# A change to a kernel

A Trainium2 kernel in Tile for eight cores. Each change is traced through the code before it is run; then its result is given, and at the end why.

## The inputs

From the reference program:

~~~python
kernel_name = 'mk_prb_d2_jaxref_r4_b24995'
~~~

The reference program's inputs, by name, type and shape, before any split over the cores:

~~~text
L0_attn_x: bfloat16 [8, 1024, 256]
L0_attn_A: bfloat16 [256, 16, 16]
L0_attn_Bm: bfloat16 [256, 16]
L0_attn_Cm: bfloat16 [256, 16]
L0_attn_Dm: bfloat16 [256]
L0_attn_ln_w: bfloat16 [256]
L0_attn_ln_b: bfloat16 [256]
L0_attn_W_out: bfloat16 [256, 256]
L0_attn_b_out: bfloat16 [256]
L0_ffn_router_weight: bfloat16 [8, 256]
L0_ffn_correction_bias: bfloat16 [8]
L0_ffn_w_gate: bfloat16 [8, 256, 128]
L0_ffn_w_up: bfloat16 [8, 256, 128]
L0_ffn_w_down: bfloat16 [8, 128, 256]
L0_ffn_sw_gate: bfloat16 [256, 128]
L0_ffn_sw_up: bfloat16 [256, 128]
L0_ffn_sw_down: bfloat16 [128, 256]
L1_attn_w_qkv: bfloat16 [768, 256]
L1_attn_w_o: bfloat16 [256, 256]
L1_ffn_wg: bfloat16 [256, 8]
L1_ffn_w1: bfloat16 [8, 256, 1024]
L1_ffn_b1: bfloat16 [8, 1024]
L1_ffn_w2: bfloat16 [8, 1024, 256]
L1_ffn_b2: bfloat16 [8, 256]
~~~

## The kernel

This version passes the check below. Parts that the changes do not touch are left out, as marked.

~~~python
import numpy as np
import ml_dtypes
import concourse.bass as bass
from concourse import mybir
from concourse.libnrt import PhysicalAddress
from concourse.replica_groups import get_dma_mask_from_physical, logical_to_physical_core_id
from concourse.kernels.custom_comms.mesh import tile_mesh_allgather_device, tile_mesh_alltoall_device
F32 = mybir.dt.float32
F16 = mybir.dt.float16
BF = mybir.dt.bfloat16
I32 = mybir.dt.int32
OP = mybir.AluOpType
AF = mybir.ActivationFunctionType
AX = mybir.AxisListType
CORES = ("core_a", "core_b", "hbm")
ALL = [list(range(8))]
CAP = 192
HC = CAP // 2
ROUNDS = -(-(512 - CAP) // CAP)
EXTRA = ROUNDS * CAP
BASE = 8 * EXTRA
def input_shard_spec():
    return {
        "L0_attn_x": (CORES, None, None),
        "L0_attn_A": (CORES, None, None),
        "L0_attn_Bm": (CORES, None),
        "L0_attn_Cm": (CORES, None),
        "L0_attn_Dm": (CORES,),
    }
def kernel(tc, ins, outs):
    nc = tc.nc
    out = outs[0]
    sb = tc.tile_pool(name="sb", bufs=1)
    wk = tc.tile_pool(name="wk", bufs=2)
    ps = tc.tile_pool(name="ps", bufs=2, space=bass.MemoryType.PSUM)
    dr = tc.tile_pool(name="dr", bufs=1, space=bass.MemoryType.DRAM)
    with sb as sb, wk as wk, ps as ps, dr as dr:
        body(tc, nc, ins, out, sb, wk, ps, dr)
def body(tc, nc, ins, out, sb, wk, ps, dr):
    V, S, G, T = nc.vector, nc.scalar, nc.gpsimd, nc.tensor
    dma = nc.sync.dma_start
    def PS(tag, dt=F32, n=512):
        return ps.tile([128, n], dt, tag=tag, name="p_" + tag, bufs={"mm": 4, "tr": 2, "ac": 2}[tag])
    def small(shape, nm, dt=F32):
        return sb.tile(shape, dt, name=nm)
    def step(g, n=1):
        for _ in range(n):
            if next(g, "end") == "end":
                return False
        return True
    def run(g):
        for _ in g:
            pass
    man = tc.manual_schedule()
    man.__enter__()
    x_sb = sb.tile([128, 8, 256], BF, name="x_sb", tag="x_sb")
    xv = ins["L0_attn_x"][0].rearrange("(t p) d -> p t d", p=128)
    Ah = sb.tile([128, 4, 16], BF, name="Ah")
# ... lines 59 to 63 left out
    chs = sb.tile([128, 264], F16, name="chs")
    S.dma_start(out=chs[:], in_=nc.inline_tensor(ch16, name="cst_h")[:, :])
    dma(out=x_sb[:, 0:4], in_=xv[:, 0:4])
    idh = chs[:, 0:128]
    mask8 = chs[:, 128:136]
    triu = chs[:, 136:264]
    idb = sb.tile([128, 128], BF, name="idb")
    dma(out=idb[:], in_=nc.inline_tensor(np.eye(128).astype(ml_dtypes.bfloat16), name="cst_b")[:, :])
    bc = sb.tile([8, 128], BF, name="bc")
# ... lines 73 to 75 left out
    rw_n = sb.tile([8, 256], BF, name="rw_n")
# ... lines 77 to 83 left out
    cf = sb.tile([128, 40], F32, name="cf")
# ... lines 85 to 90 left out
    cb_b = sb.tile([128, 8], BF, name="cb_b")
    dma(out=cb_b[:], in_=ins["L0_ffn_correction_bias"][:].unsqueeze(0).to_broadcast([128, 8]))
    Dh = sb.tile([1, 32], BF, name="Dh")
    dma(out=Dh[:], in_=ins["L0_attn_Dm"][:].unsqueeze(0))
    e127 = sb.tile([1, 128], F16, name="e127")
    dma(out=e127[:], in_=nc.inline_tensor((np.arange(128) == 127).astype(np.float16)[None, :], name="cst_e")[:, :])
    wg_sb = sb.tile([128, 9, 2, 128], BF, name="wg_sb", tag="wg")
    wu_sb = sb.tile([128, 9, 2, 128], BF, name="wu_sb", tag="wu")
    wd_sb = sb.tile([128, 9, 256], BF, name="wd_sb")
# ... lines 100 to 105 left out
    wo_n = sb.tile([128, 2, 256], BF, name="wo_n")
    dma(out=wo_n[:], in_=ins["L0_attn_W_out"].rearrange("(k p) i -> p k i", p=128))
    lnb_n = sb.tile([4, 128], BF, name="lnb_n")
    dma(out=lnb_n[0:2, :], in_=ins["L0_attn_ln_w"].rearrange("(k p) -> k p", p=128))
    dma(out=lnb_n[2:4, :], in_=ins["L0_attn_ln_b"].rearrange("(k p) -> k p", p=128))
    bo = sb.tile([1, 256], BF, name="bo")
    dma(out=bo[:], in_=ins["L0_attn_b_out"][:].unsqueeze(0))
    wgt = sb.tile([128, 2, 8], BF, name="wgt")
    dma(out=wgt[:], in_=ins["L1_ffn_wg"].rearrange("(k p) e -> p k e", p=128))
    wv_n = sb.tile([128, 2, 256], BF, name="wv_n")
    dma(out=wv_n[:], in_=ins["L1_attn_w_qkv"][512:768, :].rearrange("(k p) d -> p k d", p=128))
    wo1_n = sb.tile([128, 2, 256], BF, name="wo1_n")
    dma(out=wo1_n[:], in_=ins["L1_attn_w_o"].rearrange("(k p) f -> p k f", p=128))
    b12_n = sb.tile([80, 128], BF, name="b12_n")
    dma(out=b12_n[0:64, :], in_=ins["L1_ffn_b1"].rearrange("e (k p) -> (e k) p", p=128))
    dma(out=b12_n[64:80, :], in_=ins["L1_ffn_b2"].rearrange("e (k p) -> (e k) p", p=128))
    iota = sb.tile([128, CAP], F16, name="iota")
    dma(out=iota[:], in_=nc.inline_tensor(np.tile(np.arange(CAP, dtype=np.float16), (128, 1)), name="cst_i")[:, :])
    b2l = sb.tile([1, 2, 256], BF, name="b2l")
# ... lines 125 to 131 left out
    mhalf = sb.tile([128, 8], F32, name="mhalf")
# ... lines 133 to 135 left out
    Vt = sb.tile([128, 4, 8, 128], F16, name="Vt", tag="Vt")
    V.memset(Vt[:, 0], 0.0)
    G.memset(Vt[:, 1:4], 0.0)
    def rstd(mv, rs, nm, n):
        ve = small([128, n], "ve" + nm)
        V.tensor_scalar(ve[:], mv[:, :, 1], 1e-5, None, OP.add)
        G.tensor_tensor(rs[:], ve[:], mhalf[:, 0:n], OP.pow)
    def stats(src, tiles, st, mv):
        for t in tiles:
            V.bn_stats(st[:, t, :], src(t))
            V.bn_aggr(mv[:, t, :], st[:, t, :])
# ... lines 147 to 149 left out
    LA = wk.tile([128, 4, 128], F16, name="LA", tag="LA")
    LT = wk.tile([128, 4, 128], F16, name="LT", tag="LT")
# ... lines 152 to 154 left out
    def stat0(t):
        V.bn_stats(st0[:, t, :], x_sb[:, t, :])
        V.bn_aggr(mv0[:, t, :], st0[:, t, :])
    def pow0(h):
        ve = small([128, 4], f"ve0{h}")
        V.tensor_scalar(ve[:], mv0[:, 4 * h:4 * h + 4, 1], 1e-5, None, OP.add)
        G.tensor_tensor(rs0[:, 4 * h:4 * h + 4], ve[:], mhalf[:, 0:4], OP.pow)
    stat0(0)
    stat0(1)
    onesb = sb.tile([128, 128], BF, name="onesb")
    G.memset(onesb[:], 1.0)
    zk = sb.tile([128, 32], BF, name="zk")
    G.memset(zk[:], 0.0)
    kd = dr.tile([256, 32], BF, name="kd")
    dma(out=kd[128:256, :], in_=zk[:])
    ones_h = sb.tile([128, 128], F16, name="ones_h")
    G.memset(ones_h[:], 1.0)
    Vk = sb.tile([128, 4, 128], F16, name="Vk")
    Wk = sb.tile([128, 4, 128], F16, name="Wk")
    bct = small([128, 8], "bct")
    Cbd = sb.tile([128, 4, 8], F16, name="Cbd")
    xTr = sb.tile([128, 2, 1024], BF, name="xTr", tag="xTr")
    rwT = sb.tile([128, 2, 8], BF, name="rwT")
    def raw_T(t):
        pt = PS("tr", BF, 1024)
        for j in range(2):
            for k in range(2):
                T.transpose(pt[:, (2 * k + j) * 128:(2 * k + j + 1) * 128], x_sb[:, t + j, k::2], idb[:])
        S.activation(xTr[:, :, t * 128:(t + 2) * 128], pt[:, 0:512].rearrange("p (k q) -> p k q", k=2), AF.Copy)
    for q in range(2):
        pt = PS("tr", F16, 1024)
        for g in range(2):
            T.transpose(pt[:, g * 128:(g + 1) * 128], LA[:, 2 * q + g, :], idh)
        S.activation(LT[:, 2 * q:2 * q + 2].rearrange("p g m -> p (g m)"), pt[:, 0:256], AF.Copy)
    pt = PS("tr", BF, 1024)
    T.transpose(pt[:, 0:8], bc[:], idb[0:8, 0:8])
# ... lines 191 to 196 left out
    def kstep(p):
        LA, LT = pw["LA"], pw["LT"]
        nLA = wk.tile([128, 4, 128], F16, name="LA", tag="LA")
        nLT = wk.tile([128, 4, 128], F16, name="LT", tag="LT")
        for q in range(2):
# ... lines 202 to 207 left out
            if p < 64:
                V.tensor_copy(nLA[:, 2 * q:2 * q + 2].rearrange("p g m -> p (g m)"), pa[:, 0:256])
            S.activation(nLT[:, 2 * q:2 * q + 2].rearrange("p g m -> p (g m)"), pa[:, 256:512], AF.Copy)
        pv = PS("ac")
        for g in range(4):
# ... lines 213 to 215 left out
        V.tensor_copy(Vk[:, :, 128 - 2 * p:128 - p], pv[:, 0:4 * p].rearrange("p (g m) -> p g m", g=4))
        S.activation(Wk[:, :, p:2 * p], pv[:, 256:256 + 4 * p].rearrange("p (g m) -> p g m", g=4), AF.Copy)
        pw["LA64"] = LA
        pw["LA"], pw["LT"] = nLA, nLT
    xs = sb.tile([128, 8, 8, 32], F16, name="xs", tag="xs")
    xh = sb.tile([128, 8, 256], F16, name="xh", tag="xh")
    def mk_xs(t):
        V.tensor_scalar(xs[:, :, t, :], x_sb[:, t, :].rearrange("p (s d) -> p s d", s=8), mv0[:, t, 0:1], rs0[:, t:t + 1], OP.subtract, OP.mult)
    def mk_xh(t):
        G.tensor_copy(xh[:, t, :].rearrange("p (s d) -> p s d", s=8), xs[:, :, t, :])
    xT = sb.tile([128, 2, 1024], F16, name="xT")
    def mk_xT(t):
        pt = PS("tr", F16, 1024)
        for j in range(2):
            for k in range(2):
                T.transpose(pt[:, (2 * k + j) * 128:(2 * k + j + 1) * 128], xh[:, t + j, k::2], idh)
        S.activation(xT[:, :, t * 128:(t + 2) * 128], pt[:, 0:512].rearrange("p (k q) -> p k q", k=2), AF.Copy)
    kstep(1)
    stat0(3)
# ... lines 235 to 249 left out
    xr = sb.tile([128, 8, 8, 32], F16, name="xr", tag="xr")
# ... lines 251 to 277 left out
    def router0():
# ... lines 279 to 294 left out
        sc = sb.tile([128, 8, 8], F32, name="sc")
        S.activation(sc[:], lgm[:], AF.Tanh, scale=0.5)
        V.tensor_scalar(sc[:], sc[:], 0.5, 0.5, OP.mult, OP.add)
        cbf = sb.tile([128, 8], F32, name="cbf")
# ... lines 299 to 342 left out
        comb = sb.tile([128, 8, 8], F16, name="comb")
# ... lines 344 to 346 left out
    act = sb.tile([128, 9, 1024], F16, name="act", tag="act")
    def ffn0(h):
        hs = slice(h * 512, (h + 1) * 512)
        for e in (8, 0, 1, 2, 3, 4, 5, 6, 7):
# ... lines 351 to 354 left out
            sg = wk.tile([128, 512], F16, name="sg", tag="sg")
# ... lines 356 to 361 left out
    def actmul(h, e):
        hs = slice(h * 512, (h + 1) * 512)
        (G if e in (3, 7) else V).tensor_tensor(act[:, e, hs], act[:, e, hs], cB[h][0][:, e, :], OP.mult)
    r0 = router0()
    f0 = ffn0(0)
# ... lines 367 to 373 left out
    kr = sb.tile([128, 32], BF, name="kr")
    V.tensor_copy(kr[:], pk[:, 0:32])
    dma(out=kd[0:128, :], in_=kr[:])
    Tp = sb.tile([128, 128, 32], BF, name="Tp", tag="Tp")
    kd_ap = kd[:, :]
    dma(out=Tp[:], in_=bass.AP(kd_ap.tensor, kd_ap.offset, [[32, 128], [32, 128], [1, 32]]))
    for q in range(2):
        pt = PS("tr", F16, 1024)
        for i in range(2):
            T.transpose(pt[:, i * 128:(i + 1) * 128], Vk[:, 2 * q + i, :], idh)
        for i in range(2):
            diag = bass.AP(Vt[:].tensor, Vt[:, 2 * q + i, 0, 0:1].offset, [list(Vt[:].ap[0]), [144, 8], [1, 16]])
            S.activation(diag, pt[:, i * 128:(i + 1) * 128].rearrange("p (a b) -> p a b", a=8), AF.Copy)
    Wt = sb.tile([128, 4, 128], F16, name="Wt")
    V.tensor_copy(Wt[:, :, 1:128], Wk[:, :, 127:0:-1])
# ... lines 389 to 392 left out
    Wbd = sb.tile([128, 8, 4, 128], F16, name="Wbd", tag="Wbd")
    def mk_Wbd(c, act_=False):
        if act_:
            S.activation(Wbd[:, c].rearrange("p g t -> p (g t)"), Wt[:].rearrange("p g t -> p (g t)"), AF.Copy, scale=mask8f[:, c:c + 1])
        else:
            V.tensor_scalar(Wbd[:, c], Wt[:], mask8f[:, c:c + 1], None, OP.mult)
    raw_T(0)
# ... lines 400 to 402 left out
    Ssb = sb.tile([128, 4, 8, 8], F32, name="Ssb")
# ... lines 404 to 408 left out
    H = sb.tile([128, 4, 8, 8], F16, name="H")
    G.memset(H[:, :, :, 0:1], 0.0)
    V.tensor_copy(H[:, :, :, 1], Ssb[:, :, :, 0])
    pr = PS("tr", BF, 1024)
    for k in range(2):
        T.transpose(pr[:, k * 8:k * 8 + 8], rw_n[:, k::2], idb[0:8, 0:8])
    for c in range(1, 7):
        ph = PS("ac")
        for g in range(4):
            T.matmul(ph[:, g * 8:(g + 1) * 8], L128[:, g], H[:, g, :, c], start=True, stop=True, skip_group_check=True)
        V.tensor_tensor(H[:, :, :, c + 1], ph[:, 0:32].rearrange("p (g b) -> p g b", g=4), Ssb[:, :, :, c], OP.add)
        if c == 1:
            V.tensor_copy(rwT[:].rearrange("p k e -> p (k e)"), pr[:, 0:16])
        if c < 3:
            raw_T(2 * c + 2)
            mk_Wbd(c + 3)
        elif c < 5:
            mk_xT(2 * c - 4)
            mk_Wbd(c + 3)
        else:
            step(r0, 3)
            step(f0, 1)
    woT = sb.tile([128, 2, 256], BF, name="woT")
    wo1T = sb.tile([128, 2, 256], BF, name="wo1T")
    PT = sb.tile([128, 2, 256], F32, name="PT")
    lnf = small([128, 4], "lnf")
    b1T = small([128, 80], "b1T")
    boh = sb.tile([1, 256], F16, name="boh")
    ys = sb.tile([128, 8, 8, 32], F16, name="ys", tag="ys")
    for g in range(4):
        py = PS("mm")
        for d in range(8):
            T.matmul(py[:, d * 64:(d + 1) * 64], Tp[:, :, g * 8 + d], xr[:, :, :, g * 8 + d], start=(d == 0), stop=False, skip_group_check=True)
        for d in range(8):
            T.matmul(py[:, d * 64:(d + 1) * 64], Wbd[:, d, g, :], H[:, g].rearrange("p b c -> p (b c)"), start=False, stop=(d == 7), skip_group_check=True)
        o_ = ys[:, :, :, g * 8:(g + 1) * 8].rearrange("p b c d -> p (b c) d")
        i_ = py[:, :].rearrange("p (d q) -> p q d", d=8)
        if g == 3:
            V.tensor_copy(o_, i_)
        else:
            S.activation(o_, i_, AF.Copy)
        step(r0, 2)
    yr = sb.tile([128, 8, 8, 32], F16, name="yr", tag="yr")
    tile_mesh_alltoall_device(tc, yr[:].rearrange("p r t d -> p r (t d)"), ys[:].rearrange("p r t d -> p r (t d)"), replica_groups=ALL)
    mk_xT(6)
    for _ in range(6):
        step(f0, 1)
        step(r0, 3)
    run(r0)
    step(f0, 3)
    pt = PS("tr", F16, 1024)
    T.transpose(pt[0:64, 0:128], combs[0][:].rearrange("p e t -> p (e t)"), idh)
    cT = sb.tile([64, 128], F16, name="cT")
    V.tensor_copy(cT[:], pt[0:64, 0:128])
    cd = dr.tile([64, 128], F16, name="cd")
    dma(out=cd[:, :], in_=cT[:])
    cdv = cd[:, :].rearrange("(e t) q -> e (t q)", e=8).unsqueeze(0)
    for h in range(2):
        cB.append((sb.tile([128, 8, 512], F16, name=f"cB{h}", tag="cB" if h == 0 else "Vt"), cdv[:, :, h * 512:(h + 1) * 512].to_broadcast([128, 8, 512])))
    for h in range(2):
        dma(out=cB[h][0][:], in_=cB[h][1])
    w1_sb, w2_sb = [], []
    tags = ["ys"] + [None] * 7 + ["xs", "xr", "xTr", "xh", None, None, "yr", "cB"]
    for e in range(8):
        a = sb.tile([128, 2, 1024], BF, name=f"w1_{e}", tag=tags[2 * e] or f"w1_{e}")
        b = sb.tile([128, 8, 256], BF, name=f"w2_{e}", tag=tags[2 * e + 1] or f"w2_{e}")
        w1_sb.append(a)
        w2_sb.append(b)
    def load_experts(es):
        for e in es:
            dma(out=w1_sb[e][:], in_=ins["L1_ffn_w1"][e].rearrange("(k p) h -> p k h", p=128))
            dma(out=w2_sb[e][:], in_=ins["L1_ffn_w2"][e].rearrange("(k p) m -> p k m", p=128))
    load_experts(range(4))
    xd = [dr.tile([BASE + 8 * CAP, 256], F16, name=f"xd{h}") for h in range(2)]
    zb = sb.tile([128, 256], BF, name="zb")
    G.memset(zb[:], 0.0)
    zx = sb.tile([128, 256], F16, name="zx")
    V.memset(zx[:], 0.0)
    for h in range(2):
        dma(out=xd[h][BASE:BASE + 8 * CAP, :].rearrange("(q p) d -> p q d", p=128), in_=zx[:].unsqueeze(1).to_broadcast([128, 8 * CAP // 128, 256]))
    x1 = sb.tile([128, 8, 256], F32, name="x1")
    st2, mv2, rs2 = small([128, 8, 6], "st2"), small([128, 8, 2], "mv2"), [small([128, 4], f"rs2{h}") for h in range(2)]
    yg = sb.tile([128, 8, 2, 128], F16, name="yg", tag="Wbd")
    def ln2(h):
        for t in range(4 * h, 4 * h + 4):
            V.bn_stats(st2[:, t, :], yr[:, :, t, :])
            V.bn_aggr(mv2[:, t, :], st2[:, t, :])
            yield
        rstd(mv2[:, 4 * h:4 * h + 4], rs2[h], f"2{h}", 4)
    yns = {}
    def mk_yn(t):
        yn = wk.tile([128, 256], F16, name="yn", tag="yn", bufs=4)
        V.tensor_scalar(yn[:].rearrange("p (r d) -> p r d", r=8), yr[:, :, t, :], mv2[:, t, 0:1], rs2[t // 4][:, t % 4:t % 4 + 1], OP.subtract, OP.mult)
        yns[t] = yn
    def gelu(t):
        pt = PS("tr", F16, 1024)
        for k in range(2):
            T.transpose(pt[:, k * 128:(k + 1) * 128], yns[t][:, k * 128:(k + 1) * 128], idh)
        for k in range(2):
            S.activation(yg[:, t, k, :], pt[:, k * 128:(k + 1) * 128][:, ::-1], AF.Gelu, bias=lnf[:, 2 + k:3 + k], scale=lnf[:, k:k + 1])
    st1 = [small([128, 4, 6], f"st1{h}") for h in range(2)]
    mv1 = [small([128, 4, 2], f"mv1{h}") for h in range(2)]
    rs1 = [small([128, 4], f"rs1{h}") for h in range(2)]
    accs, xxs = {}, {}
    def mk_xx(t):
        xxs[t] = wk.tile([128, 256], F32, name="xx", tag="xx", bufs=4)
        S.activation(xxs[t][:], x_sb[:, t, :], AF.Identity, bias=nb0[:, t:t + 1], scale=rs0p[:, t:t + 1])
    def down_a(t):
        ts_ = slice(t * 128, (t + 1) * 128)
        accs[t] = acc = PS("ac" if t < 2 else "mm")[:, 0:256]
        T.matmul(acc, ones_h[0:1, 0:128], boh[:], start=True, stop=False)
        for e in (8, 0, 2, 4, 6, 1, 3, 5, 7):
            T.matmul(acc, act[:, e, ts_], wd_sb[:, e, :], start=False, stop=False)
    def down_b(t):
        acc = accs[t]
        for k in range(2):
            T.matmul(acc, yg[:, t, k, :], woT[:, k, :], start=False, stop=(k == 1))
        V.tensor_tensor(x1[:, t, :], acc, xxs[t][:], OP.add)
        V.bn_stats(st1[t // 4][:, t % 4, :], x1[:, t, :])
        V.bn_aggr(mv1[t // 4][:, t % 4, :], st1[t // 4][:, t % 4, :])
    xh1 = [sb.tile([128, 4, 256], F16, name=f"xh1{h}", tag="Tp" if h == 0 else "xh11") for h in range(2)]
    ss = [sb.tile([128, 4, 16], F16, name=f"ss{h}") for h in range(2)]
    cum = [small([128, 4, 16], f"cum{h}") for h in range(2)]
    xsum = [small([128, 2, 4], f"xsum{h}") for h in range(2)]
    sl = [small([128, 4, 8], f"sl{h}") for h in range(2)]
    sv = [small([128, 4, 8], f"sv{h}") for h in range(2)]
    cnt = [small([128, 16], f"cnt{h}") for h in range(2)]
    lv = [[], []]
    def route(h):
        rstd(mv1[h], rs1[h], f"1{h}", 4)
        yield
        xl1s = []
        for j in range(4):
            t = 4 * h + j
            xn1 = wk.tile([128, 256], F32, name="xn1", tag="xn1")
            V.tensor_scalar(xn1[:], x1[:, t, :], mv1[h][:, j, 0:1], rs1[h][:, j:j + 1], OP.subtract, OP.mult)
            S.activation(xh1[h][:, j, :], xn1[:], AF.Copy)
            xl1 = wk.tile([128, 256], F16, name="xl1", tag="xl1", bufs=4)
            (V if h else G).tensor_tensor(xl1[:], xn1[:], xh1[h][:, j, :], OP.subtract)
            xl1s.append(xl1)
            yield
        plg1 = PS("ac")
        for j in range(4):
            pt = PS("tr", F16, 1024)
            for k in range(2):
                T.transpose(pt[:, k * 128:(k + 1) * 128], xh1[h][:, j, k * 128:(k + 1) * 128], idh)
            for k in range(2):
                T.transpose(pt[:, 256 + k * 128:256 + (k + 1) * 128], xl1s[j][:, k * 128:(k + 1) * 128], idh)
            xt1 = wk.tile([128, 512], F16, name="xt1", tag="xt1")
            if j % 2:
                V.tensor_copy(xt1[:], pt[:, 0:512])
            else:
                S.activation(xt1[:], pt[:, 0:512], AF.Copy)
            yield
            for i in range(4):
                T.matmul(plg1[:, j * 8:(j + 1) * 8], xt1[:, i * 128:(i + 1) * 128], wgt[:, i % 2, :], start=(i == 0), stop=(i == 3), skip_group_check=True)
            yield
        lg1 = small([128, 4, 8], f"lg1{h}")
        V.tensor_copy(lg1[:].rearrange("p t e -> p (t e)"), plg1[:, 0:32])
        yield
        yield from top2(lg1[:], 4, f"B{h}", ss[h][:, :, 0:8], ss[h][:, :, 8:16], lv[h])
        pcu = PS("ac")
        for j in range(4):
            T.matmul(pcu[:, j * 16:j * 16 + 16], triu, ss[h][:, j, :], start=True, stop=(j == 0), skip_group_check=True)
            for j2 in range(j):
                T.matmul(pcu[:, j * 16:j * 16 + 16], ones_h[:], ss[h][:, j2, :], start=False, stop=(j2 == j - 1), skip_group_check=True)
        V.tensor_copy(cum[h][:].rearrange("p t e -> p (t e)"), pcu[:, 0:64])
        for j in range(4):
            T.matmul(pcu[:, 64:80], ones_h[:], ss[h][:, j, :], start=(j == 0), stop=(j == 3), skip_group_check=True)
        for j in range(4):
            for k in range(2):
                T.matmul(pcu[:, 80 + k * 4 + j:81 + k * 4 + j], xh1[h][:, j, k * 128:(k + 1) * 128], ones_h[:, 0:1], start=True, stop=True, skip_group_check=True)
        se = small([128, 4, 8], f"se{h}")
        V.tensor_tensor(se[:], ss[h][:, :, 0:8], ss[h][:, :, 8:16], OP.add)
        V.tensor_tensor(sl[h][:], cum[h][:, :, 0:8], cum[h][:, :, 8:16], OP.add)
        V.tensor_tensor(se[:], se[:], sl[h][:], OP.mult)
        V.tensor_scalar(sv[h][:], se[:], -1.0, None, OP.add)
        V.tensor_copy(cnt[h][:], pcu[:, 64:80])
        V.tensor_copy(xsum[h][:], pcu[:, 80:88].rearrange("p (k t) -> p k t", k=2))
        yield
    def prep(src, dst, i):
        pt = PS("tr", BF, 1024)
        for o in range(2):
            T.transpose(pt[:, o * 128:(o + 1) * 128], src[:, o, i * 128:(i + 1) * 128], idb[:])
        S.activation(dst[:, i, :], pt[:, 0:256], AF.Copy)
    l0_ = ln2(0)
    for j in range(4):
        step(l0_, 1)
        step(f0, 1)
        prep((wo_n, wo1_n)[j // 2], (woT, wo1T)[j // 2], j % 2)
    run(l0_)
    pt = PS("tr", BF, 1024)
    T.transpose(pt[:, 0:4], lnb_n[:], idb[0:4, 0:4])
    V.tensor_copy(lnf[:], pt[:, 0:4])
    V.tensor_copy(boh[:], bo[:])
    run(f0)
    step(f1, 2)
    l1_ = ln2(1)
    for j in range(4):
        step(l1_, 1)
        step(f1, 1)
        actmul(0, (3, 7, 0, 2)[j])
    run(l1_)
    for e in (4, 6, 1, 5):
        actmul(0, e)
    for t in range(4):
        mk_yn(t)
        mk_xx(t)
    actmul(1, 0)
    actmul(1, 1)
    man.__exit__(None, None, None)
    gelu(0)
    gelu(1)
    down_a(0)
    gelu(2)
    down_a(1)
    gelu(3)
    for t in range(4, 8):
        mk_yn(t)
    down_a(2)
    gelu(4)
    down_a(3)
    gelu(5)
    for t in range(4):
        down_b(t)
    gelu(6)
    gelu(7)
    ra = route(0)
    run(ra)
    def mk_PT():
        for k in range(2):
            pp = PS("mm")
            for f in range(2):
                T.matmul(pp[:, 0:256], wv_n[:, f, k * 128:(k + 1) * 128], wo1T[:, f, :], start=(f == 0), stop=(f == 1))
            V.tensor_copy(PT[:, k, :], pp[:, 0:256])
    gidx = [sb.tile([128, 4, 2], I32, name=f"gidx{h}") for h in range(2)]
    g0 = [small([128, 4], f"g0{h}") for h in range(2)]
    first = [small([128, 4], f"first{h}") for h in range(2)]
    gab = sb.tile([128, 4, 2], I32, name="gab")
    hl, ll = small([128, 4], "hl"), small([128, 4], "ll")
    wl = small([128, 2, 4], "wl")
    def gates(h):
        gd = small([128, 4], f"gd{h}")
        V.tensor_tensor(gd[:], lv[h][0][:], lv[h][1][:], OP.subtract)
        S.activation(g0[h][:], gd[:], AF.Tanh, scale=0.5)
        V.tensor_scalar(g0[h][:], g0[h][:], 0.5, 0.5, OP.mult, OP.add)
    def places(h):
        w_ = small([128, 4, 8], f"w_{h}")
        V.tensor_scalar(w_[:], sl[h][:], float(CAP), None, OP.is_gt)
        V.tensor_tensor(w_[:], w_[:], eover.unsqueeze(1).to_broadcast([128, 4, 8]), OP.mult)
        V.tensor_tensor(w_[:], w_[:], sl[h][:], OP.add)
        V.tensor_tensor(w_[:], w_[:], ebase.unsqueeze(1).to_broadcast([128, 4, 8]), OP.add)
        rk = []
        for k in range(2):
            w2_ = small([128, 4, 8], f"w2{h}{k}")
            r_ = small([128, 4], f"r_{h}{k}")
            V.tensor_tensor(w2_[:], w_[:], ss[h][:, :, 8 * k:8 * k + 8], OP.mult)
            V.tensor_reduce(r_[:], w2_[:], AX.X, OP.add)
            rk.append(r_)
        V.tensor_tensor(first[h][:], rk[0][:], rk[1][:], OP.is_lt)
        rlo, rhi = small([128, 4], f"rlo{h}"), small([128, 4], f"rhi{h}")
        V.tensor_tensor(rlo[:], rk[0][:], rk[1][:], OP.min)
        V.tensor_tensor(rhi[:], rk[0][:], rk[1][:], OP.max)
        V.tensor_copy(gidx[h][:, :, 0], rlo[:])
        V.tensor_copy(gidx[h][:, :, 1], rhi[:])
        if h:
            V.tensor_scalar(hl[:], rhi[:], BASE + 6 * CAP - 0.5, None, OP.is_gt)
            V.tensor_scalar(ll[:], rlo[:], BASE + 6 * CAP - 0.5, None, OP.is_gt)
            dl = small([128, 4], "dl")
            V.tensor_tensor(dl[:], rlo[:], rhi[:], OP.subtract)
            V.tensor_tensor(dl[:], dl[:], hl[:], OP.mult)
            V.tensor_tensor(rhi[:], rhi[:], dl[:], OP.add)
            for m_, r_ in ((hl, rlo), (ll, rhi)):
                V.tensor_scalar(dl[:], r_[:], -1.0, float(BASE), OP.mult, OP.add)
                V.tensor_tensor(dl[:], dl[:], m_[:], OP.mult)
                V.tensor_tensor(r_[:], r_[:], dl[:], OP.add)
            V.tensor_copy(gab[:, :, 0], rlo[:])
            V.tensor_copy(gab[:, :, 1], rhi[:])
        sc_ = []
        for j in range(4):
            for k in range(2):
                d_ = G.indirect_dma_start(out=xd[h][:, :], out_offset=bass.IndirectOffsetOnAxis(ap=gidx[h][:, j, k:k + 1], axis=0),
                                     in_=xh1[h][:, j, :], in_offset=None, bounds_check=BASE + 8 * CAP - 1)
                for p_ in sc_:
                    tc.declare_no_dep(d_.ins, p_, reason="rows of different tokens")
                sc_.append(d_.ins)
    yd = [dr.tile([8 * (CAP + EXTRA), 256], BF, name=f"yd{h}") for h in range(2)]
    def one_hot(j, col):
        o_ = wk.tile([128, CAP], F16, name=f"oh{j}", tag=f"oh{j}")
        V.tensor_scalar(o_[:], iota[:], col, None, OP.is_equal)
        return o_
    def slots_pe(h, oh):
        px = PS("mm")
        for k in range(2):
            for j in range(4):
                T.matmul(px[:, k * CAP:(k + 1) * CAP], xh1[h][:, j, k * 128:(k + 1) * 128], oh[j][:], start=(j == 0), stop=(j == 3), skip_group_check=True)
        return px
    def slots_load(h, e):
        xsl = wk.tile([128, 2, 256], F16, name="xsl", tag="LA")[0:HC]
        dma(out=xsl[:], in_=xd[h][BASE + e * CAP:BASE + (e + 1) * CAP, :].rearrange("(j p) d -> p j d", p=HC))
        return xsl
    def slots_T(xsl):
        px = PS("tr", F16, 1024)
        for k in range(2):
            for j in range(2):
                T.transpose(px[:, k * CAP + j * HC:k * CAP + (j + 1) * HC], xsl[:, j, k * 128:(k + 1) * 128], idh[0:HC, 0:HC])
        return px
    def take(px, xg=None):
        if xg is None:
            xg = wk.tile([128, 2, CAP], F16, name="xg", tag="xg")
        S.activation(xg[:, :, :].rearrange("p k c -> p (k c)"), px[:, 0:2 * CAP], AF.Copy)
        return xg
    def layer1(xg, w1, b_, hb=None, between=None):
        if hb is None:
            hb = wk.tile([128, 8, CAP], BF, name="hb", tag="hb")
        for m in range(0, 8, 2):
            ph = PS("mm")
            for i in range(2):
                for k in range(2):
                    T.matmul(ph[:, i * CAP:(i + 1) * CAP], w1[:, k, (m + i) * 128:(m + i + 1) * 128], xg[:, k, :], start=(k == 0), stop=(k == 1), skip_group_check=True)
            S.activation(hb[:, m, :], ph[:, 0:CAP], AF.Relu, bias=b_[:, m:m + 1])
            V.tensor_scalar(hb[:, m + 1, :], ph[:, CAP:2 * CAP], b_[:, m + 1:m + 2], 0.0, OP.add, OP.max)
            if m == 2 and between:
                between()
        return hb
    def layer2(hb, w2, b_, between=None, yT=None):
# ... lines 735 to 742 left out
        if yT is None:
            yT = wk.tile([128, 2, CAP], BF, name="yT", tag="yT")
        S.activation(yT[:, 0, :], pys[0][:, 0:CAP], AF.Identity, bias=b_[:, 0:1])
        V.tensor_scalar(yT[:, 1, :], pys[1][:, 0:CAP], b_[:, 1:2], None, OP.add)
        return yT
    def back(yT, rows):
        pt = PS("tr", BF, 1024)
        for j in range(2):
            for o in range(2):
                T.transpose(pt[0:HC, (2 * j + o) * 128:(2 * j + o + 1) * 128], yT[:, o, j * HC:(j + 1) * HC], idb[:])
        yt = wk.tile([128, 2, 256], BF, name="yt", tag="LT")[0:HC]
        V.tensor_copy(yt[:].rearrange("p j d -> p (j d)"), pt[0:HC, 0:512])
        dma(out=rows, in_=yt[:])
    def ffn1(npe):
        xgs, hbs, yts, xsl, ohs = {}, {}, {}, {}, {}
        def fetch(u):
            h, e = u // 8, u % 8
            if u < npe:
                ohs[u] = [one_hot(j, sv[h][:, j, e:e + 1]) for j in range(4)]
            elif u < 16:
                xsl[u] = slots_load(h, e)
        def x_(u):
            if u < 16:
                xgs[u] = take(slots_pe(u // 8, ohs[u]) if u < npe else slots_T(xsl[u]))
                if u > 1:
                    fetch(u + 2)
        def l1(u, between=None):
            e = u % 8
            hbs[u] = layer1(xgs[u], w1_sb[e], b1T[:, e * 8:e * 8 + 8], None, between)
        def bk(u):
            h, e = u // 8, u % 8
            back(yts[u], yd[h][BASE + e * CAP:BASE + (e + 1) * CAP, :].rearrange("(j p) d -> p j d", p=HC))
# ... lines 775 to 792 left out
        for e in (6, 7):
            for j in range(2):
# ... lines 795 to 798 left out
                if j:
                    V.tensor_copy(yl[0:HC, e - 6, j, :], py[0:HC, 0:256])
                else:
                    S.activation(yl[0:HC, e - 6, j, :], py[0:HC, 0:256], AF.Copy)
            if e == 6:
                yield
# ... lines 805 to 807 left out
    def to_tokens(pps, e):
        for j in range(2):
            for t in range(4):
                o_ = pps[t // 2][:, (t % 2) * 256:(t % 2 + 1) * 256]
                T.matmul(o_, ohT[0:HC, e - 6, j, t, :], yl[0:HC, e - 6, j, :], start=(e == 6 and j == 0 and t % 2 == 0), stop=(e == 7 and j == 1), skip_group_check=True)
                plast[4 + t] = o_
    yl = sb.tile([128, 2, 2, 256], BF, name="yl", tag="x_sb")
    ohT = sb.tile([128, 2, 2, 4, 128], F16, name="ohT", tag="xT")
    plast = {}
    def turn(e):
        ohs = []
        for t in range(4):
            oh = wk.tile([128, CAP], F16, name=f"oh{t}", tag=f"oh{t}")
            V.tensor_scalar(oh[:], iota[:], sv[1][:, t, e:e + 1], wl[:, e - 6, t:t + 1], OP.is_equal, OP.mult)
            ohs.append(oh)
        yield
        pt = PS("tr", F16, 1024)
        for t in range(4):
            for j in range(2):
                T.transpose(pt[0:HC, (4 * j + t) * 128:(4 * j + t + 1) * 128], ohs[t][:, j * HC:(j + 1) * HC], idh)
        for j in range(2):
            o_, i_ = ohT[0:HC, e - 6, j].rearrange("p t q -> p (t q)"), pt[0:HC, j * 512:(j + 1) * 512]
            if j:
                V.tensor_copy(o_, i_)
            else:
                S.activation(o_, i_, AF.Copy)
    gv = [small([128, 4, 2], f"gv{h}") for h in range(2)]
    av = small([128, 256], "av")
    base = x1
    call = small([128, 8, 16], "call")
    def exchange_counts():
        cn2 = small([128, 16], "cn2")
        V.tensor_tensor(cn2[:], cnt[0][:], cnt[1][:], OP.add)
        tile_mesh_allgather_device(tc, call[:], cn2[:], "R p f -> S p R f", replica_groups=ALL)
    def capacity():
        ctmp = small([128, 8, 16], "ctmp")
        V.tensor_tensor(ctmp[:], call[:], ltm[:].unsqueeze(2).to_broadcast([128, 8, 16]), OP.mult)
        prior = small([128, 16], "prior")
        V.tensor_reduce(prior[:], ctmp[:].rearrange("p r f -> p f r"), AX.X, OP.add)
        tot0 = small([128, 8], "tot0")
        V.tensor_reduce(tot0[:], call[:, :, 0:8].rearrange("p r f -> p f r"), AX.X, OP.add)
        V.tensor_tensor(prior[:, 8:16], prior[:, 8:16], tot0[:], OP.add)
        for h in range(2):
            if h:
                V.tensor_tensor(prior[:], prior[:], cnt[0][:], OP.add)
            g1 = small([128, 4], f"g1{h}")
            V.tensor_scalar(g1[:], g0[h][:], -1.0, 1.0, OP.mult, OP.add)
            pos = small([128, 4, 16], f"pos{h}")
            V.tensor_tensor(pos[:], cum[h][:], prior[:].unsqueeze(1).to_broadcast([128, 4, 16]), OP.add)
            V.tensor_scalar(pos[:], pos[:], 2048.0, None, OP.is_le)
            V.tensor_tensor(pos[:], pos[:], ss[h][:], OP.mult)
            vl = small([128, 4, 2], f"vl{h}")
            V.tensor_reduce(vl[:], pos[:].rearrange("p t (k e) -> p t k e", k=2), AX.X, OP.add)
            V.tensor_tensor(vl[:, :, 0], vl[:, :, 0], g0[h][:], OP.mult)
            V.tensor_tensor(vl[:, :, 1], vl[:, :, 1], g1[:], OP.mult)
            if h:
                wa = small([128, 4], "wa")
                for e in (6, 7):
                    V.tensor_tensor(wl[:, e - 6, :], ss[1][:, :, e], vl[:, :, 0], OP.mult)
                    V.tensor_tensor(wa[:], ss[1][:, :, 8 + e], vl[:, :, 1], OP.mult)
                    V.tensor_tensor(wl[:, e - 6, :], wl[:, e - 6, :], wa[:], OP.add)
            gd_ = small([128, 4], f"gdf{h}")
            V.tensor_tensor(gd_[:], vl[:, :, 0], vl[:, :, 1], OP.subtract)
            V.tensor_tensor(gd_[:], gd_[:], first[h][:], OP.mult)
            V.tensor_tensor(gv[h][:, :, 0], vl[:, :, 1], gd_[:], OP.add)
            V.tensor_tensor(gv[h][:, :, 1], vl[:, :, 0], gd_[:], OP.subtract)
        gd_ = small([128, 4], "gdl")
        V.tensor_tensor(gd_[:], gv[1][:, :, 0], gv[1][:, :, 1], OP.subtract)
        V.tensor_tensor(gd_[:], gd_[:], hl[:], OP.mult)
        V.tensor_tensor(gv[1][:, :, 1], gv[1][:, :, 1], gd_[:], OP.add)
        for k, m_ in enumerate((hl, ll)):
            V.tensor_tensor(gd_[:], gv[1][:, :, k], m_[:], OP.mult)
            V.tensor_tensor(gv[1][:, :, k], gv[1][:, :, k], gd_[:], OP.subtract)
        xst = small([128, 2, 2], "xst")
        for h in range(2):
            V.tensor_reduce(xst[:, :, h], xsum[h][:], AX.X, OP.add)
        xsv = small([128, 2], "xsv")
        V.tensor_tensor(xsv[:], xst[:, :, 0], xst[:, :, 1], OP.add)
        pav = PS("ac")
        for k in range(2):
            T.matmul(pav[:, 0:256], xsv[:, k:k + 1].to_broadcast([128, 128]), PT[:, k, :], start=(k == 0), stop=(k == 1))
        V.tensor_copy(av[:], pav[:, 0:256])
        for t in range(8):
            G.tensor_tensor(base[:, t, :], x1[:, t, :], av[:], OP.add)
    fin = sb.tile([128, 8, 256], BF, name="fin", tag="wg")
    ylo = {}
    def gather(y_, rows, idx):
        G.indirect_dma_start(out=y_[:], out_offset=None, in_=rows, in_offset=bass.IndirectOffsetOnAxis(ap=idx, axis=0))
    yhi = {}
    def combine_gather(tiles):
        for t in tiles:
            h, j = t // 4, t % 4
            for k, d in enumerate((ylo, yhi)):
                d[t] = wk.tile([128, 256], BF, name=f"yk{k}", tag=("yn", "xl1")[k], bufs=4)
                gather(d[t], yd[h][:, :], gidx[h][:, j, k:k + 1])
    def add_row(t, k, o_=None):
        h, j = t // 4, t % 4
        V.scalar_tensor_tensor((base if o_ is None else o_)[:, t, :], (ylo, yhi)[k][t][:], gv[h][:, j, k:k + 1], base[:, t, :], OP.mult, OP.add)
    def combine(t):
        add_row(t, 0)
        add_row(t, 1, fin)
    def store(every, t0, n, ranks):
        for r in ranks:
            dma(out=out[r, t0 * 128:(t0 + n) * 128].rearrange("(t p) d -> p t d", p=128), in_=every[:, r, :].rearrange("p (t d) -> p t d", t=n))
    def collect(pieces, before):
        ev = [rcv[(t0 - 4) // 2][:, :, (t0 % 2) * 256:(t0 % 2 + n) * 256] for t0, n in pieces]
        with tc.collective(replica_groups=ALL, shared_outs=[p_[:] for p_ in rcv], sems=len(pieces)) as tcc:
            before()
            for i, (t0, n) in enumerate(pieces):
                for arm in tc.SwitchCoreId([mybir.EngineType.Pool], n=256):
                    rank, node = arm.logical % 8, arm.node_id_4
                    phys = [logical_to_physical_core_id(arm.logical - rank + r, node) for r in range(8)]
                    root = PhysicalAddress.from_phys(phys[0], node_id=node)
                    if rank:
                        tcc.remote_dma(ev[i][:, rank, :], fin[:, t0:t0 + n, :].rearrange("p t d -> p (t d)"), remote_sem=tcc.sems[i],
                                       pid=root.pnc, routing_id=root.rid, dma_engine_mask=get_dma_mask_from_physical(phys[rank], phys[0]))
                    else:
                        if i == 0:
                            tcc.wait_entry_barrier(synchronizes=[p_[:] for p_ in rcv])
                        tcc.wait_inc(tcc.sems[i], sum(bin(get_dma_mask_from_physical(phys[r], phys[0])).count("1") for r in range(1, 8)), acquire=[ev[i]])
        for t0, n in pieces:
            dma(out=out[0, t0 * 128:(t0 + n) * 128].rearrange("(t p) d -> p t d", p=128), in_=fin[:, t0:t0 + n, :])
        for i, (t0, n) in enumerate(pieces):
            for t in range(n):
                dma(out=out[1:8, (t0 + t) * 128:(t0 + t + 1) * 128].rearrange("r p d -> p r d"), in_=ev[i][:, 1:8, t * 256:(t + 1) * 256])
    def fullest():
        cs = small([128, 2, 8], "cs")
        for h in range(2):
            V.tensor_tensor(cs[:, h, :], cnt[h][:, 0:8], cnt[h][:, 8:16], OP.add)
        cm = small([128, 1], "cm")
        V.tensor_reduce(cm[:], cs[:].rearrange("p h e -> p (h e)"), AX.X, OP.max)
        cmi = sb.tile([128, 1], I32, name="cmi")
        V.tensor_copy(cmi[:], cm[:])
        return nc.values_load(cmi[0:1, 0:1], min_val=0, max_val=512)
    def overflow(most):
        with tc.If(most > CAP):
            keys = [small([128, 4, 2], f"key{h}") for h in range(2)]
            ov, kw = small([128, 4, 8], "ov"), small([128, 4, 8], "kw")
            for h in range(2):
                V.tensor_scalar(ov[:], sl[h][:], float(CAP), None, OP.is_gt)
                V.tensor_tensor(kw[:], sl[h][:], ekey.unsqueeze(1).to_broadcast([128, 4, 8]), OP.add)
                V.tensor_tensor(ov[:], ov[:], kw[:], OP.mult)
                for k in range(2):
                    V.tensor_tensor(kw[:], ov[:], ss[h][:, :, 8 * k:8 * k + 8], OP.mult)
                    V.tensor_reduce(keys[h][:, :, k], kw[:], AX.X, OP.add)
                V.tensor_scalar(keys[h][:], keys[h][:], -1.0, None, OP.add)
            wt = sb.tile([128, 2, 2048], BF, name="wt", tag="Vt")
            bcur = small([128, 10], "bcur")
            hbx = sb.tile([128, 12, CAP], BF, name="hbx", tag="wu")
            rows = [yd[h][0:BASE, :].rearrange("(q j p) d -> q p j d", j=2, p=HC) for h in range(2)]
            with tc.For_i(0, 8, 1) as e:
                w1, w2 = wt[:, 0].rearrange("p (k h) -> p k h", k=2), wt[:, 1].rearrange("p (k m) -> p k m", k=8)
                dma(out=w1, in_=ins["L1_ffn_w1"][bass.ds(e, 1)].rearrange("a (k p) h -> p (a k) h", p=128))
                dma(out=w2, in_=ins["L1_ffn_w2"][bass.ds(e, 1)].rearrange("a (k p) m -> p (a k) m", p=128))
                V.tensor_copy(bcur[:, 0:8], b1T[:, bass.ds(e * 8, 8)])
                V.tensor_copy(bcur[:, 8:10], b1T[:, bass.ds(e * 2 + 64, 2)])
                with tc.For_i(0, ROUNDS, 1) as rnd:
                    for h in range(2):
                        key, oh = keys[h], []
                        for j in range(4):
                            o_ = one_hot(j, key[:, j, 0:1])
                            V.scalar_tensor_tensor(o_[:], iota[:], key[:, j, 1:2], o_[:], OP.is_equal, OP.add)
                            oh.append(o_)
                        yT = layer2(layer1(take(slots_pe(h, oh), hbx[:, 8:10, :]), w1, bcur, hbx[:, 0:8, :]), w2, bcur[:, 8:10], None, hbx[:, 10:12, :])
                        back(yT, rows[h][bass.ds(e * ROUNDS + rnd, 1)].rearrange("q p j d -> p (q j) d"))
                        V.tensor_scalar(key[:], key[:], float(-CAP), None, OP.add)
    gf = ffn1(4)
    step(gf, 1)
    run(f1)
    for e in (3, 2, 5, 4, 7, 6):
        actmul(1, e)
    for t in range(4, 8):
        mk_xx(t)
    load_experts(range(4, 8))
    pb = PS("tr", BF, 1024)
    T.transpose(pb[:, 0:80], b12_n[:], idb[0:80, 0:80])
    V.tensor_copy(b1T[:], pb[:, 0:80])
    for t in range(4, 8):
        down_a(t)
        down_b(t)
    r1 = route(1)
    step(r1, 1)
    places(0)
    step(gf, 1)
    step(r1, 4)
    step(gf, 2)
    run(r1)
    mk_PT()
    step(gf, 2)
    places(1)
    exchange_counts()
    most = fullest()
    step(gf, 1)
    gates(0)
    gates(1)
    capacity()
    step(gf, 5)
    rcv = []
    def mk_rcv(i):
        rcv.append(sb.tile([128, 8, 512], BF, name=f"rcv{i}", tag=("Wbd", "Tp")[i]))
        dma(out=rcv[i][:].rearrange("p r f -> p (r f)").rearrange("p (n f) -> p n f", f=256), in_=zb[:].unsqueeze(1).to_broadcast([128, 16, 256]))
    mk_rcv(0)
    overflow(most)
    man = tc.manual_schedule()
    man.__enter__()
    mk_rcv(1)
    step(gf, 20 - 12)
    combine_gather([0, 1, 2, 3])
    step(gf, 3)
    for t in range(4):
        combine(t)
        if t < 3:
            step(gf, 1)
    every = sb.tile([128, 8, 1024], BF, name="every", tag="act")
    tile_mesh_allgather_device(tc, every[:], fin[:, 0:4, :].rearrange("p t d -> p (t d)"), "R p f -> S p R f", replica_groups=ALL)
    t6, t7 = turn(6), turn(7)
    step(t6)
    step(gf, 1)
    run(t6)
    step(t7)
    step(gf, 1)
    run(t7)
    step(gf, 1)
    store(every, 0, 4, range(3))
    step(gf, 2)
    store(every, 0, 4, range(3, 8))
    step(gf, 1)
    def last_rows():
        for k, d in enumerate((ylo, yhi)):
            for t in range(4, 8):
                d[t] = wk.tile([128, 256], BF, name=f"yk{k}", tag=("yn", "xl1")[k], bufs=4)
                gather(d[t], yd[1][0:BASE + (5 + k) * CAP, :], gab[:, t - 4, k:k + 1])
        add_row(4, 0)
        run(gf)
        for t in range(5, 8):
            add_row(t, 0)
        for t in range(4, 8):
            V.tensor_tensor(base[:, t, :], plast[t], base[:, t, :], OP.add)
            add_row(t, 1, fin)
    collect([(4, 2), (6, 2)], last_rows)
    man.__exit__(None, None, None)
~~~

## The check

Each version is built for the chip and then run in the instruction-level simulator with its race detector on. The run must end, and the outputs must be finite and agree with the reference within bounds. A version can fail by a data race, a semaphore race, a deadlock, NaN or inf, wrong values, a read of memory that it has not written, or a refusal by the build. The simulator fills memory that was never written with NaN and refuses most reads of bytes that still belong to an earlier tile. Tile gives a tile its slot at its first write; tiles of one tag take their slots in the order in which the code first writes them, while other ready work may be reordered; a deadlock over slots is found when the kernel is built.

## Change 1, to the kernel above

~~~diff
--- before.py
+++ after.py
@@ -502,10 +502,11 @@
         yns[t] = yn
     def gelu(t):
         pt = PS("tr", F16, 1024)
+        for i in range(2):
+            for k in range(2):
+                T.transpose(pt[:, (2 * k + i) * 128:(2 * k + i + 1) * 128], yns[t + i][:, k * 128:(k + 1) * 128], idh)
         for k in range(2):
-            T.transpose(pt[:, k * 128:(k + 1) * 128], yns[t][:, k * 128:(k + 1) * 128], idh)
-        for k in range(2):
-            S.activation(yg[:, t, k, :], pt[:, k * 128:(k + 1) * 128][:, ::-1], AF.Gelu, bias=lnf[:, 2 + k:3 + k], scale=lnf[:, k:k + 1])
+            S.activation(yg[:, t:t + 2, k, :], pt[:, k * 256:(k + 1) * 256].rearrange("p (i q) -> p i q", i=2)[:, :, ::-1], AF.Gelu, bias=lnf[:, 2 + k:3 + k], scale=lnf[:, k:k + 1])
     st1 = [small([128, 4, 6], f"st1{h}") for h in range(2)]
     mv1 = [small([128, 4, 2], f"mv1{h}") for h in range(2)]
     rs1 = [small([128, 4], f"rs1{h}") for h in range(2)]
@@ -618,21 +619,17 @@
     actmul(1, 1)
     man.__exit__(None, None, None)
     gelu(0)
-    gelu(1)
     down_a(0)
     gelu(2)
     down_a(1)
-    gelu(3)
     for t in range(4, 8):
         mk_yn(t)
     down_a(2)
     gelu(4)
     down_a(3)
-    gelu(5)
     for t in range(4):
         down_b(t)
     gelu(6)
-    gelu(7)
     ra = route(0)
     run(ra)
     def mk_PT():
@@ -900,9 +897,9 @@
             for k, d in enumerate((ylo, yhi)):
                 d[t] = wk.tile([128, 256], BF, name=f"yk{k}", tag=("yn", "xl1")[k], bufs=4)
                 gather(d[t], yd[h][:, :], gidx[h][:, j, k:k + 1])
-    def add_row(t, k, o_=None):
+    def add_row(t, k, o_=None, eng=V):
         h, j = t // 4, t % 4
-        V.scalar_tensor_tensor((base if o_ is None else o_)[:, t, :], (ylo, yhi)[k][t][:], gv[h][:, j, k:k + 1], base[:, t, :], OP.mult, OP.add)
+        eng.scalar_tensor_tensor((base if o_ is None else o_)[:, t, :], (ylo, yhi)[k][t][:], gv[h][:, j, k:k + 1], base[:, t, :], OP.mult, OP.add)
     def combine(t):
         add_row(t, 0)
         add_row(t, 1, fin)
@@ -1039,8 +1036,9 @@
                 gather(d[t], yd[1][0:BASE + (5 + k) * CAP, :], gab[:, t - 4, k:k + 1])
         add_row(4, 0)
         run(gf)
-        for t in range(5, 8):
-            add_row(t, 0)
+        add_row(5, 0)
+        for t in range(6, 8):
+            add_row(t, 0, None, G)
         for t in range(4, 8):
             V.tensor_tensor(base[:, t, :], plast[t], base[:, t, :], OP.add)
             add_row(t, 1, fin)
~~~

### Trace

1. The hunks in order.
 - `gelu(t)` now serves tiles t and t+1. It makes four transposes into one "tr" PSUM tile, columns (2k+i)*128, and two `S.activation` calls that write `yg[:, t:t+2, k, :]`.
 - The calls `gelu(1)`, `gelu(3)`, `gelu(5)` and `gelu(7)` are removed. This touches tags "yn" (4 slots), "tr" (2), "Wbd" (`yg`) and the order against `down_a` and `down_b`.
 - `add_row` gains `eng=V`, and the instruction is issued on `eng`.
 - In `last_rows`, rows 6 and 7 of the k=0 add move from V to G. This touches `base`, `ylo` and `gv[1]`, all in SBUF.

2. Columns in `gelu`. The tile is 1024 F16 wide, 2048 bytes, one bank.
 - i=0,k=0 writes 0:128, and i=0,k=1 writes 256:384.
 - i=1,k=0 writes 128:256, and i=1,k=1 writes 384:512.
 - The read for k=0 is `pt[:, 0:256]` split "(i q)" with i=2: i=0 is columns 0:128 and i=1 is 128:256. For k=1 it is 256:512, so i=0 is 256:384.
 
 Each read finds the tile and channel half written for it, and all four blocks are written before either activation.

3. Does the reversal still act inside one tile only? The old read was `pt[:, k * 128:(k + 1) * 128][:, ::-1]`, reversing 128 tokens. The new read reverses after the split, `[:, :, ::-1]`, so q runs 127 to 0 within each i while i keeps its order. Reversing before the split would have swapped the two tiles; this does not. A negative last step on a three-dim pattern already occurs in `Wk[:, :, 127:0:-1]`.

4. Shapes of the activation. The output `yg[:, t:t+2, k, :]` from [128, 8, 2, 128] is [128, 2, 128], steps 256 and 1. The input is [128, 2, 128], steps 128 and -1. The output lies in SBUF as F16, so the 4-byte rule for PSUM writes does not apply. `bias=lnf[:, 2 + k:3 + k]` and `scale=lnf[:, k:k + 1]` are per partition. A partition is a channel after the transpose, and the channel set depends on k alone, so both tiles may share them. The last trip, t=6, writes `yg[:, 6:8]`, inside 8.

5. Could four transposes in one bank damage each other? The Trainium skill's PSUM page says a 2-byte transpose clears the bank's written-bits, never accumulates, and places elements properly on aligned pairs with unit step. Each block starts at a multiple of 256 bytes and has 128 elements. Clearing bits leaves data, and no matmul accumulates in this tile, so all four blocks survive.

6. Are all `yns` entries present? `mk_yn(t)` for 0..3 runs before `man.__exit__`, ahead of `gelu(0)` (0,1) and `gelu(2)` (2,3). Then `mk_yn(4..7)` precedes `gelu(4)` (4,5) and `gelu(6)` (6,7). No key is missing.

7. Slots of "yn", bufs=4. Tiles 0 to 3 fill them. `mk_yn(4)` takes the slot of `yns[0]`, whose readers are the transposes in `gelu(0)`; `mk_yn(6)` and `mk_yn(7)` need `gelu(2)`. Both calls are traced before the `mk_yn` loop, so no release lies behind its claimant. A cycle would need `gelu(2)` after `mk_yn(6)`, which is not the order.

8. Is `yg` written before `down_b` reads it? `down_b(0..3)` reads t=0..3, filled by `gelu(0)` and `gelu(2)`, both earlier. `down_b(4..7)` comes much later than `gelu(4)` and `gelu(6)`. The "Wbd" slot was last read by the `py` matmuls, before the alltoall; `mk_rcv(0)` claims it after the last `down_b`.

9. PSUM pressure: "tr" sees four gelu tiles instead of eight, each freed by its activations. "ac" still holds `accs[0]` and `accs[1]`, and "mm" two of four until `down_b`; the gelu path claims neither. No new claim arises.

10. Operands of the G add: output `base[:, t, :]` F32, which is `x1` in SBUF; `ylo[t]` BF in SBUF from tag "yn"; `gv[1][:, j, 0:1]` an F32 per-partition scalar in SBUF; `base[:, t, :]`. The skill's PSUM page bars GpSimd from PSUM. The PSUM operand `plast[t]` stays in `V.tensor_tensor(base[:, t, :], plast[t], ...)`, so that bar is not met. The skill does not say whether GpSimd takes `scalar_tensor_tensor`; it names `tensor_tensor` and `tensor_copy`. Mult and add are ordinary elementwise ops, but this leaves some build risk.

11. Values and ordering of rows 6 and 7. `gv[1]` is written by V in `capacity`; `base` by `G.tensor_tensor(base[:, t, :], x1[:, t, :], av[:], OP.add)`; `ylo[6]`, `ylo[7]` by the gathers. Afterwards V reads `base[:, 6, :]` for the `plast` add. These are ordinary tile accesses, and Tile emits the semaphores, manual schedule included for data dependencies. GpSimd cores do not synchronise among themselves, but each core reads only its own 16 partitions here, and the DMA data is awaited by semaphore. The in-place output is the identical pattern to its input.

12. Can G stall in a cycle? G's order in `last_rows` is eight gathers, then adds 6 and 7, then the Pool arms of the collective. The gathers read `yd[1]` up to experts 4 and 5, and their slots wait on `combine(0..3)` on V, traced earlier. The printed part of the `gf` tail uses V, S and T; part of `ffn1` is omitted. The adds follow `run(gf)` in the trace, so nothing in `gf` can queue behind them. V waits on G for row 6, and G waits on the gather only. The `remote_dma` of `fin` on Pool sits after V's final adds, which need G's adds, already ahead in G's queue. The chain is acyclic.

13. Name binding: `eng=V` binds after V exists in `body`, and `add_row(t, 0, None, G)` leaves `o_` None, so it writes `base`. Row 4 stays before `run(gf)`, row 5 follows, and rows 6 and 7 run once each. All four k=0 rows are covered.

14. Weighing. The data path of both edits closes. The riskiest new access is G's read-modify-write of `base[:, 6:8, :]` beside V; it closes through Tile's dependency on `V.tensor_tensor(base[:, t, :], plast[t], base[:, t, :], OP.add)`. What remains is a possible refusal of `scalar_tensor_tensor` on GpSimd, which no printed line supports. The forecast is a pass.

Verdict before the run: it passes the check (chance of passing: 82 in 100).

### Result

The version was refused by the build.

~~~text
ValueError: I-3188: Engine Pool is invalid for TensorScalarPtr instruction. Must be DVE. A scalar_tensor_tensor runs only on the Vector engine (DVE), and the compiler refuses the program. Use nc.vector.scalar_tensor_tensor
~~~

## Trying a fix

Step 10 of the trace named this risk of a build refusal. The message's Pool is `eng=G`, passed by `add_row(t, 0, None, G)` for rows 6 and 7, and its TensorScalarPtr is what `eng.scalar_tensor_tensor` becomes. The repair keeps both rows on G, spelled as two `tensor_tensor` calls.

~~~diff
--- before.py
+++ after.py
@@ -900,5 +900,11 @@
     def add_row(t, k, o_=None, eng=V):
         h, j = t // 4, t % 4
-        eng.scalar_tensor_tensor((base if o_ is None else o_)[:, t, :], (ylo, yhi)[k][t][:], gv[h][:, j, k:k + 1], base[:, t, :], OP.mult, OP.add)
+        dst = (base if o_ is None else o_)[:, t, :]
+        if eng is G:
+            yw = wk.tile([128, 256], F32, name="yw", tag="xn1")
+            G.tensor_tensor(yw[:], (ylo, yhi)[k][t][:], gv[h][:, j, k:k + 1].to_broadcast([128, 256]), OP.mult)
+            G.tensor_tensor(dst, yw[:], base[:, t, :], OP.add)
+        else:
+            V.scalar_tensor_tensor(dst, (ylo, yhi)[k][t][:], gv[h][:, j, k:k + 1], base[:, t, :], OP.mult, OP.add)
     def combine(t):
         add_row(t, 0)
~~~

G already runs `tensor_tensor` on mixed dtypes for `xl1`, so both new calls should build. The F32 product keeps the precision, and "xn1" has two slots of this size, last read in `route(1)`, so no space is added. New risks are the stepless broadcast input on G and whatever the refusal hid in the merged `gelu`, whose columns and slots close in steps 2 to 8. Chance of passing: 88 in 100.

The patched version passed the check.

The run confirms that the build takes the two Pool `tensor_tensor` calls, the broadcast of `gv` included, and that the values stay within bounds; the patched version was not run on a chip. The patch cures the fault and keeps rows 6 and 7 on G. It gives up the single fused instruction and uses an F32 tile of tag "xn1" for each row. No printed line shows another place to mend.

## Why change 1 failed

The rule is the one that the build's message states: a `scalar_tensor_tensor` runs only on the Vector engine, whatever its operands or arithmetic. Before the change `add_row` wrote `V.scalar_tensor_tensor` outright, so no call could send it elsewhere. The new parameter `eng` removed that protection. The patch cures this fault for the check, since Pool is left with an instruction that the build accepts there.

On a chip. The build refuses this version, so no program exists and nothing reaches a chip.

The trace in hindsight. Step 10 met the deciding place and let it go. It called mult and add "ordinary elementwise ops" and left only "some build risk". Legality was judged from the arithmetic, though the engine rule attaches to the instruction. Step 14 then set the refusal aside because "no printed line supports" it.

The printed code gave a strong hint, short of proof. In the kernel before the change each printed `scalar_tensor_tensor` is on V, in `add_row` and in `overflow`, and so is each printed `tensor_scalar`. The printed compute work on G is `memset`, `tensor_copy` and `tensor_tensor`. The edit was the first printed use of this builder on Pool.

Steps 2 to 9, on `gelu`, agree with the patched version, which keeps that pairing and passed. Step 12 has a slip that did not decide the result: it says that "G waits on the gather only", while G's adds also wait for `gv[1]`, which V writes in `capacity`. That write is traced earlier, so it closes no cycle.

To carry over. When a change moves an instruction to another engine, check that this exact instruction is allowed there, apart from its arithmetic and operand memories; `scalar_tensor_tensor` belongs on the Vector engine alone, as the message states.
